# Two gated cross-attention layers, neuron top-k selection and a mixture of experts

A Trainium2 kernel in raw Bass, and a series of changes to it. Each change is traced through the code, then its result is given.

The kernel keeps the 2048 tokens of `x_sb` in SBUF as 16 tiles and runs two attention layers over 8 batches, with top-k neuron selections between them, then routing with a shared feed-forward and 16 experts. Sync issues the DMAs, the tensor engine does matmuls and transposes into the eight PSUM banks of `ps`, the scalar engine evaluates activations and copies out of PSUM, the vector engine does statistics and elementwise work, and GPSIMD builds `kbd` and `Vpad` and the inverse deviations. The SBUF buffers are slices of a few hand-placed regions, and many share bytes at different phases. Order between engines comes from explicit semaphores with counted targets, many of them computed from loop indices. Two-slot buffers such as `hT`, `eo` and `expert_w`, and PSUM banks 4 and 5, alternate by the parity of the unit.

## The inputs

The reference program's inputs, by name, type and shape:

~~~text
x: float32 [8, 256, 256]
ctx_1024: float32 [8, 77, 256]
mask_1x1xSxS2_bk1: bool [1, 1, 256, 77]
g_xattn: float32 [2]
g_ffn: float32 [2]
L0_xattn_Wq: float32 [256, 256]
L0_xattn_bq: float32 [256]
L0_xattn_Wk: float32 [256, 256]
L0_xattn_bk: float32 [256]
L0_xattn_Wv: float32 [256, 256]
L0_xattn_bv: float32 [256]
L0_xattn_Wp: float32 [256, 256]
L0_xattn_bp: float32 [256]
L0_ffn_input_patterns: float32 [2048, 256]
L0_ffn_process_input_weights: float32 [1024, 2048]
L0_ffn_process_values: float32 [1024, 128]
L0_ffn_output_input_weights: float32 [2048, 128]
L0_ffn_output_patterns: float32 [2048, 256]
L1_xattn_Wq: float32 [256, 256]
L1_xattn_bq: float32 [256]
L1_xattn_Wk: float32 [256, 256]
L1_xattn_bk: float32 [256]
L1_xattn_Wv: float32 [256, 256]
L1_xattn_bv: float32 [256]
L1_xattn_Wo: float32 [256, 256]
L1_xattn_bo: float32 [256]
L1_ffn_gate_w: float32 [16, 256]
L1_ffn_Wg: float32 [16, 512, 256]
L1_ffn_Wu: float32 [16, 512, 256]
L1_ffn_Wd: float32 [16, 256, 512]
L1_ffn_Ws_g: float32 [512, 256]
L1_ffn_Ws_u: float32 [512, 256]
L1_ffn_Ws_d: float32 [256, 512]
~~~

## The kernel

This version passes the check below. Parts that the changes do not touch are left out, as marked.

~~~python
from contextlib import ExitStack
import concourse.bass as bass
from concourse import mybir
from concourse.alu_op_type import AluOpType as ALU
ACT = mybir.ActivationFunctionType
AX = mybir.AxisListType.X
F32 = mybir.dt.float32
BF16 = mybir.dt.bfloat16
U16 = mybir.dt.uint16
U8 = mybir.dt.uint8
U32 = mybir.dt.uint32
P = 128
B, S, D = 8, 256, 256
T = B * S
DC = D // P
H, HD, SK = 16, 16, 77
NG, GH = 3, 6
GR = GH * HD
KB = B * SK
NI, NP_, NO, DV = 2048, 1024, 2048, 128
TOP_I, TOP_P, TOP_O = NI // 8, NP_ // 8, NO // 8
E, F, CAP = 16, 512, 32
FC = F // P
EPS = 1e-5
MASKED = -float(2.0 ** 100)
C_ID, C_ONE, C_TRI, C_PAR, C_PW, C_SEL, C_IOTA, C_HM, C_PERM, C_GATE, C_END = (
    0, 128, 256, 384, 448, 464, 472, 504, 510, 606, 610)
def flamingo_kernel(nc, x_d, ctx_d, gates_d, mask_d, maskT_d, const_d, kone_d,
                    ropeA_d, ropeB_d, attn_d, pat_d, piw_d,
                    pv_d, oiw_d, op_d, gate_d, wg_d, wu_d, wd_d, sg_d, su_d, sd_d, out_d):
    with ExitStack() as ctx:
        def sem(name):
            return ctx.enter_context(nc.semaphore(name))
        def region(name, cols):
            whole = ctx.enter_context(nc.sbuf_tensor(name, [P, cols], F32))
            at = [0]
            def take(n, start=None):
                lo = at[0] if start is None else start
                at[0] = lo + n
                assert at[0] <= cols, (name, at[0], cols)
                return whole[:, lo:lo + n]
            return take
        keep = region("keep", 13700)
        x_sb = keep(T // P * D).rearrange("p (t d) -> p t d", d=D)
        xnT_s = keep(DC * T)
        xnT = xnT_s.rearrange("p (c t) -> p c t", c=DC)
        qT = xnT_s[:, 0:2 * NG * S].rearrange("p (s g q) -> p s g q", s=2, g=NG)
        qraw = xnT_s[:, 1536:2304].rearrange("p (g q) -> p g q", g=NG)
# ... lines 49 to 51 left out
        xn = xn_s.rearrange("p (s t d) -> p s t d", s=2, d=D)
        xnT_b = keep(DC * S).rearrange("p (c t) -> p c t", c=DC)
        cst = keep(C_END)
        ident, onesf = cst[:, C_ID:C_ONE], cst[:, C_ONE:C_TRI]
# ... lines 56 to 90 left out
        XT = big(E * DC * S, 2048).rearrange("p (e c t) -> p e c t", e=E, c=DC)
        EO = big(4 * B * D, 0).rearrange("p (g b d) -> p g b d", g=4, b=B)
# ... lines 93 to 96 left out
        V = vp(B * D).rearrange("p (b d) -> p b d", b=B)
        Vpad = vp(2 * H * 32).rearrange("p (s h m) -> p s h m", s=2, h=H)
        PT = vp(H * S).rearrange("p (h q) -> p h q", h=H)
        mpad_s = vp(2 * NG * P)
        mpad = mpad_s.rearrange("p (t g m) -> p t g m", t=2, g=NG)
        GWT = vp(B * 4 * S, 0).rearrange("p (b g t) -> p b g t", b=B, g=4)
        att = region("att", 10600)
        awt = att(2176 + 518)
        wq = awt[:, 0:576].rearrange("p (c g m) -> p c g m", c=DC, g=NG)
        wk = awt[:, 576:1152].rearrange("p (c g m) -> p c g m", c=DC, g=NG)
        wv = awt[:, 1152:1664].rearrange("p (c m) -> p c m", c=DC)
        wp = awt[:, 1664:2176].rearrange("p (c m) -> p c m", c=DC)
        bv, bp, bq, bk = awt[:, 2176:2432], awt[:, 2432:2688], awt[:, 2688:2691], awt[:, 2691:2694]
        ctxT = att(DC * KB).rearrange("p (c n) -> p c n", c=DC)
        kT = att(NG * KB).rearrange("p (g n) -> p g n", g=NG)
        kbd = att(2 * NG * GH * SK).rearrange("p (s h k) -> p s h k", s=2, k=SK)
        rope = att(2 * S)
        ropeA, ropeB = rope[:, 0:S], rope[:, S:2 * S]
        attnT = att(DC * S).rearrange("p (c q) -> p c q", c=DC)
        pat = att(1024).rearrange("p (s j c n) -> p s j c n", s=2, j=2, c=DC)
        ew = att(2 * 3072, 0)
        hgl = att(2 * 512).rearrange("p (f n) -> p f n", f=2)
        eo = att(2 * 2 * D).rearrange("p (s t d) -> p s t d", s=2, d=D)
        GW = att(1024).rearrange("p (t n) -> p t n", t=2)
        G = xn_s.rearrange("p (t n) -> p t n", t=2)
        probs, sc2_s, work, posm = (tk[:, 256 * j:256 * j + 256] for j in range(4))
        sc2 = sc2_s.rearrange("p (t m) -> p t m", t=2)
        posT = wpad_s[:, 0:256].rearrange("p (t m) -> p t m", t=2)
        cum = wpad_s[:, 256:512]
        ps = ctx.enter_context(nc.psum_tensor("ps", [P, 8, 512], F32))
        ps_all = ps[:, :, :]
        def weights(base):
            return (base[:, 0:1024].rearrange("p (c f) -> p c f", c=DC),
                    base[:, 1024:2048].rearrange("p (c f) -> p c f", c=DC),
                    base[:, 2048:3072].rearrange("p (f d) -> p f d", f=FC))
        expert_w = [weights(ew[:, 3072 * s:3072 * s + 3072]) for s in range(2)]
        shared_w = weights(sw)
        x_in, const_in, attn_in, mask_in = sem("x_in"), sem("const_in"), sem("attn_in"), sem("mask_in")
        kone_in, pat_in = sem("kone_in"), [sem("pat_in0"), sem("pat_in1")]
# ... lines 136 to 138 left out
        out_done = sem("out_done")
        cleared, prepared, tanh_done, bqs_done = sem("cleared"), sem("prepared"), sem("tanh_done"), sem("bqs_done")
        stat_done, mv_done, veps_done, rstd_done = sem("stat_done"), sem("mv_done"), sem("veps_done"), sem("rstd_done")
        xn_done, xt_ps, xt_done = sem("xn_done"), sem("xt_ps"), sem("xt_done")
# ... lines 143 to 152 left out
        any_ps, any_done = sem("any_ps"), sem("any_done")
        ia_ps, ia_done = sem("ia_ps"), [sem(f"ia_done{j}") for j in range(4)]
        tk_step, tk_cnt, tk_tot = sem("tk_step"), sem("tk_cnt"), sem("tk_tot")
        pr_ps, pr_copied, pr_cols, pa_done = sem("pr_ps"), sem("pr_copied"), sem("pr_cols"), sem("pa_done")
# ... lines 157 to 165 left out
        block = ctx.enter_context(nc.Block())
        def bslice(b):
            return bass.ds(b * S, S)
        def ktslice(b):
            return bass.ds(b * SK, SK)
        def tiles(b):
            return bass.ds(b * 2, 2)
        def steps(eng, layer, step):
            step(8 * layer, 0, 0, True, False)
            with eng.Fori(0, (B - 2) // 2) as t:
                for j in range(2):
                    b = t * 2 + (1 + j)
                    step(b + 8 * layer, b, (1 + j) % 2, False, False)
            step(8 * layer + B - 1, B - 1, (B - 1) % 2, False, True)
        @block.sync
        def _(sp):
            sp.dma_start(x_sb[:, 0:4, :], x_d.rearrange("(t p) d -> p t d", p=P)[:, 0:4, :]).then_inc(x_in, 16)
            sp.dma_start(cst[:, 0:C_GATE], const_d).then_inc(const_in, 16)
            sp.dma_start(gates, gates_d).then_inc(const_in, 16)
            sp.dma_start(awt, attn_d[0, :, 0:2694]).then_inc(attn_in, 16)
            sp.dma_start(ctxT, ctx_d).then_inc(attn_in, 16)
            for s in range(2):
                sp.dma_start(kbd[GR:P, s, :, :], kone_d).then_inc(kone_in, 16)
            sp.dma_start(x_sb[:, 4:16, :], x_d.rearrange("(t p) d -> p t d", p=P)[:, 4:16, :]).then_inc(x_in, 16)
            sp.dma_start(mask_w, mask_d.rearrange("p t k -> p (t k)")).then_inc(mask_in, 16)
            sp.dma_start(maskT_w, maskT_d).then_inc(mask_in, 16)
            sp.dma_start(ropeA[0:GR, :], ropeA_d).then_inc(mask_in, 16)
            sp.dma_start(ropeB[0:GR, :], ropeB_d).then_inc(mask_in, 16)
            for s in range(2):
                sp.dma_start(pat[:, s], pat_d[s]).then_inc(pat_in[s], 16)
            sp.dma_start(piw, piw_d).then_inc(piw_in, 16)
            sp.dma_start(pvt, pv_d).then_inc(piw_in, 16)
            sp.dma_start(oiw, oiw_d).then_inc(piw_in, 16)
            sp.wait_ge(proj_ps, B)
            sp.wait_ge(x_done, B)
            sp.dma_start(awt, attn_d[1, :, 0:2694]).then_inc(attn_in, 16)
            sp.dma_start(gate, gate_d).then_inc(gate_in, 16)
            with sp.Fori(1, 4) as t:
                for s in range(2):
                    sp.wait_ge(ia_ps, t * 16 + (8 * s - 8))
                    sp.dma_start(pat[:, s], pat_d[t * 2 + s]).then_inc(pat_in[s], 16)
            sp.wait_ge(pr_ps, 1)
            sp.dma_start(opt, op_d).then_inc(op_in, 16)
            sp.wait_ge(x_done, 2 * B)
            for w, d in zip(shared_w, (sg_d, su_d, sd_d)):
                sp.dma_start(w, d).then_inc(sw_in, 16)
            for e in range(2):
                for w, d in zip(expert_w[e], (wg_d, wu_d, wd_d)):
                    sp.dma_start(w, d[e]).then_inc(ew_in[e], 16)
            def expert_traffic(t, q, load):
                s = q % 2
                if load:
                    sp.wait_ge(down_ps, t * 4 + (B + q + 1))
                    for w, d in zip(expert_w[s], (wg_d, wu_d, wd_d)):
                        sp.dma_start(w, d[t * 4 + (q + 2)]).then_inc(ew_in[s], 16)
                sp.wait_ge(down_done, t * 4 + (B + q + 1))
                for g in range(4):
                    sp.dma_start(EO[32 * q:32 * q + 32, t, g::4, :], eo[32 * g:32 * g + 32, s, :, :]
                                 ).then_inc(eo_moved[s], 16)
            with sp.Fori(0, 3) as t:
                for q in range(4):
                    expert_traffic(t, q, True)
            for q in range(4):
                expert_traffic(3, q, q < 2)
            for b in range(B):
                sp.wait_ge(y_done, b + 1)
                sp.dma_start(out_d.rearrange("(t p) d -> p t d", p=P)[:, 2 * b:2 * b + 2, :],
                             x_sb[:, 2 * b:2 * b + 2, :]).then_inc(out_done, 16)
            sp.wait_ge(out_done, 16 * B)
        @block.gpsimd
        def _(pool):
            pool.memset(mhalf, -0.5).then_inc(cleared, 1)
            pool.memset(eps, EPS).then_inc(cleared, 1)
            pool.memset(mpad_s, 0.0).then_inc(cleared, 1)
            pool.memset(Vpad.rearrange("p s h m -> p (s h m)"), 0.0).then_inc(cleared, 1)
            pool.memset(PT.rearrange("p h q -> p (h q)"), 0.0).then_inc(cleared, 1)
            pool.memset(kbd[0:GR].rearrange("p s h k -> p (s h k)"), 0.0).then_inc(cleared, 1)
            pool.memset(wpad_s, 0.0).then_inc(cleared, 1)
            def inv_std(n):
                pool.wait_ge(mv_done, n * 2 + 2)
                pool.tensor_tensor(veps, mv[:, :, 1], eps, ALU.add).then_inc(veps_done, 1)
                pool.wait_ge(veps_done, n + 1)
                pool.tensor_tensor(rstd, veps, mhalf, ALU.pow).then_inc(rstd_done, 1)
            def block_keys(i, b, s, first):
                if not first:
                    pool.wait_ge(pv_ps, i - 1)
                for g in range(NG):
                    ins = pool.tensor_tensor(
                        kbd[0:GR, s, GH * g:GH * g + GH, :],
                        kT[0:GR, g, ktslice(b)].unsqueeze(1).to_broadcast([GR, GH, SK]),
                        hmask[0:GR, :].unsqueeze(2).to_broadcast([GR, GH, SK]), ALU.mult)
                for a in range(2):
                    ins = pool.tensor_copy(
                        Vpad[0:SK, s].rearrange("p (h a) m -> p h a m", a=2)[:, :, a, HD * a:HD * a + HD],
                        V[0:SK, bass.ds(b, 1), :].rearrange("p o (h a m) -> p (o h) a m", a=2, m=HD)[:, :, a, :])
                ins.then_inc(kbd_done, 1)
            def rotary_a(b):
                pool.wait_ge(q_raw, b + 1)
                pool.tensor_tensor(qrot[0:GR], qraw[0:GR], ropeA[0:GR].unsqueeze(1).to_broadcast([GR, NG, S]),
                                   ALU.mult).then_inc(q_mulA, 1)
            pool.wait_ge(cleared, 7)
            for layer in range(2):
                inv_std(16 * layer)
                if layer == 0:
                    pool.wait_ge(const_in, 32)
                if layer == 1:
                    for j in range(6):
                        g, nh = divmod(j, 2)
                        pool.wait_ge(k_raw, j + 1)
                        pool.tensor_tensor(
                            kT[0:GR, g, 308 * nh:308 * nh + 308].rearrange("p (b k) -> p b k", k=SK),
                            kraw[0:GR, g, 308 * nh:308 * nh + 308].rearrange("p (b k) -> p b k", k=SK),
                            ropeA[0:GR, 0:SK].unsqueeze(1).to_broadcast([GR, 4, SK]), ALU.mult).then_inc(k_mulA, 1)
                pool.wait_ge(kT_done, 6 * (layer + 1))
                pool.wait_ge(v_done, B * (layer + 1))
                block_keys(8 * layer, 0, 0, layer == 0)
                if layer == 1:
                    rotary_a(0)
                def step(i, b, s, first, last, layer=layer):
                    if last:
                        return
                    inv_std(i + (8 * layer + 1))
                    block_keys(i + 1, b + 1, 1 - s, False)
                    if layer == 1:
                        rotary_a(b + 1)
                steps(pool, layer, step)
                with pool.Fori(0, B) as b:
                    inv_std(b + (16 * layer + 8))
        @block.scalar
        def _(act):
            act.wait_ge(const_in, 32)
            act.activation(tg, gates, ACT.Tanh).then_inc(tanh_done, 1)
            def copy_xt(n, out, bank=2):
                act.wait_ge(xt_ps, n + 1)
                act.activation(out, ps[:, bank, :].rearrange("p (c t) -> p c t", c=DC), ACT.Copy
                               ).then_inc(xt_done, 1)
            def q_out(i, s, layer):
                act.wait_ge(q_ps, i + 1)
                if layer == 0:
                    act.wait_ge(bqs_done, 1)
                for g in range(NG):
                    src = ps[0:GR, 1 + g // 2, S * (g % 2):S * (g % 2) + S]
                    if layer == 0:
                        ins = act.activation(qT[0:GR, s, g, :], src, ACT.Identity, bias=bqs[0:GR, g:g + 1],
                                             scale=-0.25)
                    else:
                        ins = act.activation(qraw[0:GR, g, :], src, ACT.Identity, bias=bq[0:GR, g:g + 1], scale=1.0)
                ins.then_inc(q_done if layer == 0 else q_raw, 1)
            for layer in range(2):
                act.wait_ge(attn_in, 32 + 16 * layer)
                for j in range(6):
                    g, nh = divmod(j, 2)
                    act.wait_ge(k_ps, 6 * layer + j + 1)
                    dst = (kT if layer == 0 else kraw)[0:GR, g, 308 * nh:308 * nh + 308]
                    act.activation(dst, ps[0:GR, 1 + j, 0:308], ACT.Identity, bias=bk[0:GR, g:g + 1], scale=1.0
                                   ).then_inc(kT_done if layer == 0 else k_raw, 1)
                copy_xt(16 * layer, xnT_b)
                q_out(8 * layer, 0, layer)
                def step(i, b, s, first, last, layer=layer):
                    if not last:
                        copy_xt(i + (8 * layer + 1), xnT_b)
                    for t in range(2):
                        act.wait_ge(mT_ps, i * 2 + (t + 1))
# ... lines 329 to 346 left out
                with act.Fori(0, 4) as t:
                    for u in range(4):
                        for g in range(4):
                            ch = t * 4 + u
                            act.wait_ge(ia_ps, t * 16 + (4 * u + g + 1))
                            for h in range(2):
                                part = ps[:, 3 + g, S * h:S * h + S]
                                ins = act.activation(part, part, ACT.Gelu,
                                                     accum_out=acts[:, bass.ds(ch * 8 + (2 * g + h), 1)])
                            ins.then_inc(ia_done[g], 1)
                act.wait_ge(pr_ps, 1)
                act.activation(pcp, ps[:, 2:4, :].rearrange("p a n -> p (a n)"), ACT.Copy).then_inc(pr_copied, 1)
# ... lines 359 to 366 left out
            for b in range(B):
                copy_xt(24 + b, xnT[:, :, bslice(b)], bank=1 + b % 2)
            act.wait_ge(rt_dve, 2)
            act.activation(probs, probs, ACT.Exp).then_inc(rt_act, 1)
# ... lines 371 to 379 left out
            def gelus(u):
                for f in range(2):
                    act.wait_ge(gu_ps, u * 2 + (f + 1))
                    act.activation(hgl[:, f, :], ps[:, 2 * f, :], ACT.Gelu).then_inc(gelu_done, 1)
            def expert_out(u, s, reused):
                act.wait_ge(down_ps, u + 1)
                if reused is not None:
                    act.wait_ge(eo_moved[s], reused)
                act.activation(eo[:, s], ps[:, 4 + s, :].rearrange("p (t d) -> p t d", t=2), ACT.Copy
                               ).then_inc(down_done, 1)
            with act.Fori(0, B) as b:
                gelus(b)
            with act.Fori(0, 4) as t:
                for q in range(4):
                    u = t * 4 + (B + q)
                    gelus(u)
                    if q > 0:
                        expert_out(u - 1, (q - 1) % 2, t * 128 + 64 * ((q - 1) // 2))
                expert_out(u, 1, t * 128 + 64)
        @block.tensor
        def _(pe):
            def mm(out, lhsT, rhs, start=True, stop=True):
                return pe.matmul(out, lhsT, rhs, start=start, stop=stop, skip_group_check=True)
            def transpose_xn(n, src, bank=2):
                pe.wait_ge(xn_done, n * 2 + 2)
                for c in range(DC):
                    for t in range(2):
                        at = (c * 2 + t) * P
                        ins = pe.transpose(ps[:, bank, at:at + P], src[:, t, P * c:P * c + P], ident)
                ins.then_inc(xt_ps, 1)
            def project_q(i, n):
                pe.wait_ge(xt_done, n + 1)
                for g in range(NG):
                    out = ps[0:GR, 1 + g // 2, S * (g % 2):S * (g % 2) + S]
                    for c in range(DC):
                        ins = mm(out, wq[:, c, g, :], xnT_b[:, c, :], c == 0, c == DC - 1)
                ins.then_inc(q_ps, 1)
            def swap_pairs(b):
                pe.wait_ge(q_raw, b + 1)
                for g in range(NG):
                    ins = mm(ps[0:GR, 1 + g // 2, S * (g % 2):S * (g % 2) + S], perm[0:GR, :], qraw[0:GR, g, :])
                ins.then_inc(q_perm, 1)
            def project_out(i):
                pe.wait_ge(attn_done, i + 1)
                for t in range(2):
                    for c in range(DC):
                        ins = mm(ps[:, 1, D * t:D * t + D], attnT[:, c, P * t:P * t + P], wp[:, c, :],
                                 c == 0, c == DC - 1)
                ins.then_inc(proj_ps, 1)
            pe.wait_ge(const_in, 32)
            for layer in range(2):
# ... lines 431 to 439 left out
                for b in range(B):
                    bank = 7 if b % 2 == 0 else 0
                    if b >= 2:
                        pe.wait_ge(v_done, 8 * layer + b - 1)
# ... lines 444 to 447 left out
                if layer == 1:
                    for j in range(6):
                        g, nh = divmod(j, 2)
                        pe.wait_ge(k_raw, j + 1)
                        mm(ps[0:GR, 1 + j, 0:308], perm[0:GR, :], kraw[0:GR, g, 308 * nh:308 * nh + 308]
                           ).then_inc(k_perm, 1)
                    pe.wait_ge(prepared, 6)
                    pe.wait_ge(v_done, 8 * layer + 7)
                    mm(ps[:, 7, 0:S], ones_b[0:SK, :], seen[0:SK, :]).then_inc(any_ps, 1)
# ... lines 457 to 462 left out
                pe.wait_ge(v_done, 8 * layer + 8)
                pe.wait_ge(prepared, 6)
                pe.wait_ge(kone_in, 32)
                pe.wait_ge(cleared, 7)
                def step(i, b, s, first, last, layer=layer):
                    n = i + 8 * layer
                    def row_scores(t):
                        for g in range(NG):
                            bank = (3, 4, 5)[g] if t == 0 else (6, 7, 0)[g]
                            out = ps[:, bank, 0:GH * SK]
                            ins = mm(out, qT[0:GR, s, g, P * t:P * t + P],
                                     kbd[0:GR, s, GH * g:GH * g + GH, :].rearrange("p h k -> p (h k)"),
                                     True, layer == 0)
                            if layer == 1:
                                ins = mm(out.rearrange("p (h k) -> p h k", k=SK), ident_b,
                                         maskb[:, t, 0:SK].unsqueeze(1).to_broadcast([P, GH, SK]), False, True)
                        ins.then_inc(rowmax_ps, 1)
# ... lines 480 to 496 left out
                    def key_scores(k):
                        for m in range(4):
                            h = 4 * k + m
                            out = ps[0:SK, 3 + 2 * (k % 2) + m // 2, S * (m % 2):S * (m % 2) + S]
                            ins = mm(out, kbd[:, s, h, :], qT[:, s, h // GH, :], True, layer == 0)
                            if layer == 1:
                                ins = mm(out, ident_b[:, 0:SK], maskTb, False, True)
                        ins.then_inc(score_ps, 1)
                    pe.wait_ge(mT_done, i * 2 + 2)
# ... lines 506 to 508 left out
                    key_scores(2)
                    if layer == 1 and not last:
                        swap_pairs(b + 1)
                    pe.wait_ge(exp_done, i * 4 + 2)
                    key_scores(3)
                    for c in range(DC):
                        pe.wait_ge(exp_done, i * 4 + (2 * c + 2))
                        for a in range(2):
                            for bank, den in ((7, False), (0, True)):
                                for j in range(4):
                                    h = 8 * c + 2 * j + a
                                    lhsT = par[:, a, :] if den else Vpad[:, s, h, :]
                                    ins = mm(ps[32 * j:32 * j + 32, bank, S * c:S * c + S], lhsT, PT[:, h, :],
                                             a == 0, a == 1)
                    ins.then_inc(pv_ps, 1)
                    if last:
                        project_out(i)
                steps(pe, layer, step)
                if layer == 1:
                    break
                with pe.Fori(0, B // 2) as t:
                    for j in range(2):
                        b = t * 2 + j
                        pe.wait_ge(xt_done, b + 7)
                        if j == 0:
                            pe.wait_ge(x_done, B)
                        transpose_xn(b + 8, xn[:, j], bank=1 + j)
                pe.wait_ge(xt_done, 2 * B)
                with pe.Fori(0, 4) as t:
                    for u in range(4):
                        if u % 2 == 0:
                            pe.wait_ge(pat_in[u // 2], t * 16 + 16)
                        for g in range(4):
                            pe.wait_ge(ia_done[g], t * 4 + u)
                            for c in range(DC):
                                ins = mm(ps[:, 3 + g, :], pat[:, u // 2, u % 2, c, :], xnT[:, c, 512 * g:512 * g + 512],
                                         c == 0, c == DC - 1)
                            ins.then_inc(ia_ps, 1)
                def top_k(j, chunks):
                    base = (0, 36, 71)[j]
                    with pe.Fori(0, 16) as it:
                        pe.wait_ge(tk_cnt, it + (base + 1))
                        mm(ps[:, 7, 0:8], ones_b, cntb).then_inc(tk_tot, 1)
                    pe.wait_ge(tk_cnt, base + 17)
                    mm(ps[:, 7, 0:8], ones_b, cntb).then_inc(tk_tot, 1)
                    with pe.Fori(0, 16) as it:
                        pe.wait_ge(tk_cnt, it + (base + 18))
                        mm(ps[:, 7, 0:8], ones_b, cntb).then_inc(tk_tot, 1)
                    pe.wait_ge(tk_cnt, base + 34)
                    mm(ps[:, 7, 0:8], ones_b, cntb).then_inc(tk_tot, 1)
                    pe.wait_ge(tk_cnt, base + 35)
                    n = 8 * chunks
                    mm(ps[:, 7, 0:n], tri_b, eqb[:, 0:n], True, False)
                    for d in range(1, chunks):
                        ins = mm(ps[:, 7, 8 * d:n], ones_b, eqb[:, 0:n - 8 * d], False, d == chunks - 1)
                    ins.then_inc(tk_tot, 1)
                top_k(0, 16)
# ... lines 566 to 606 left out
            for b in range(B):
# ... lines 608 to 611 left out
                for t in range(2):
                    for c in range(DC):
                        ins = mm(ps[:, 6, E * (2 * b + t):E * (2 * b + t) + E],
                                 xnT[:, c, P * (2 * b + t):P * (2 * b + t) + P], gate[:, c, :], c == 0, c == DC - 1)
            ins.then_inc(rt_pe, 1)
            pe.wait_ge(rt_dve, 5)
# ... lines 618 to 624 left out
            for b in range(B):
# ... lines 626 to 628 left out
                for c in range(DC):
                    for t in range(2):
                        ins = mm(ps[:, c, :], xn_all[:, 2 * b + t, P * c:P * c + P], G[:, t, :], t == 0, t == 1)
                    ins.then_inc(disp_ps, 1)
                pe.wait_ge(gw_done, 2 * b + 2)
                if b >= 1:
                    pe.wait_ge(gwt_done, b)
# ... lines 636 to 639 left out
                ins.then_inc(gwt_ps, 1)
            pe.wait_ge(disp_done, DC * B)
            pe.wait_ge(gwt_done, B)
            def gate_up(u, f, w, rhs, first=False):
                if not first:
                    pe.wait_ge(h_done, u * 2 + (f - 1))
                for bank, m in ((2 * f, w[0]), (2 * f + 1, w[1])):
                    for a in range(2):
                        at = P * (2 * f + a)
                        for c in range(DC):
                            ins = mm(ps[:, bank, S * a:S * a + S], m[:, c, at:at + P], rhs(c), c == 0, c == DC - 1)
                ins.then_inc(gu_ps, 1)
            def down(u, s, w, wait_bank):
                pe.wait_ge(h_done, u * 2 + 2)
                if wait_bank:
                    pe.wait_ge(down_done, u - 1)
                for t in range(2):
                    for f in range(FC):
                        ins = mm(ps[:, 4 + s, D * t:D * t + D], hT[:, s, f, P * t:P * t + P], w[2][:, f, :],
                                 f == 0, f == FC - 1)
                ins.then_inc(down_ps, 1)
            pe.wait_ge(sw_in, 48)
            with pe.Fori(0, B // 2) as t:
                for s in range(2):
                    u = t * 2 + s
                    def rhs(c, u=u):
                        return xnT[:, c, bslice(u)]
                    if s == 1:
                        gate_up(u, 0, shared_w, rhs)
                    else:
                        pe.wait_ge(h_done, t * 4)
                        gate_up(u, 0, shared_w, rhs, True)
                    gate_up(u, 1, shared_w, rhs)
                    pe.wait_ge(down_done, t * 2)
                    down(u, s, shared_w, False)
            with pe.Fori(0, 4) as t:
                for q in range(4):
                    s = q % 2
                    u = t * 4 + (B + q)
                    pe.wait_ge(ew_in[s], t * 96 + 48 * (q // 2 + 1))
                    def rhs(c, q=q):
                        return XT[:, t * 4 + q, c, :]
                    gate_up(u, 0, expert_w[s], rhs)
                    if q > 0:
                        down(u - 1, 1 - s, expert_w[1 - s], True)
                    gate_up(u, 1, expert_w[s], rhs)
                down(u, 1, expert_w[1], True)
            for s in range(2):
                pe.wait_ge(eo_moved[s], 64 * E // 2)
            pe.wait_ge(down_done, B + E)
            for b in range(B):
                if b >= 2:
                    pe.wait_ge(y_done, b - 1)
                for t in range(2):
                    for g in range(4):
                        ins = mm(ps[:, 6 + b % 2, D * t:D * t + D], GWT[:, b, g, P * t:P * t + P], EO[:, g, b, :],
                                 g == 0, g == 3)
                ins.then_inc(comb_ps, 1)
        @block.vector
        def _(dve):
            dve.wait_ge(const_in, 32)
            dve.tensor_copy(ones_b, onesf).then_inc(prepared, 1)
            dve.tensor_copy(tri_b, cst[:, C_TRI:C_PAR]).then_inc(prepared, 1)
            dve.tensor_copy(ident_b, ident).then_inc(prepared, 1)
            def stats(n, b):
                for t in range(2):
                    dve.bn_stats(bn[:, t, :], x_sb[:, b * 2 + t, :]).then_inc(stat_done, 1)
                dve.wait_ge(stat_done, n * 2 + 2)
                dve.memset(scrap, 0.0)
                for t in range(2):
                    dve.bn_aggr(mv[:, t, :], bn[:, t, :]).then_inc(mv_done, 1)
            def normalise(n, b, out):
                dve.wait_ge(rstd_done, n + 1)
                for t in range(2):
                    dve.tensor_scalar(out[:, t, :], x_sb[:, b * 2 + t, :], mv[:, t, 0:1], rstd[:, t:t + 1],
                                      ALU.subtract, ALU.mult).then_inc(xn_done, 1)
            def add_projection(i, b, layer):
                dve.wait_ge(proj_ps, i + 1)
                dve.tensor_tensor(ytmp.rearrange("p (t d) -> p t d", t=2),
                                  ps[:, 1, :].rearrange("p (t d) -> p t d", t=2),
                                  bp.unsqueeze(1).to_broadcast([P, 2, D]), ALU.add).then_inc(bias_done, 1)
                dve.wait_ge(bias_done, i + 1)
                xt = x_sb[:, tiles(b), :]
                dve.scalar_tensor_tensor(out=xt, in0=ytmp.rearrange("p (t d) -> p t d", t=2),
                                         scalar=tg[:, layer:layer + 1], in1=xt, op0=ALU.mult, op1=ALU.add
                                         ).then_inc(x_done, 1)
            def rotary_b(i, b, s):
                dve.wait_ge(q_perm, b + 1)
                dve.tensor_tensor(qT[0:GR, s], ps_all[0:GR, 1:3, :].rearrange("p a n -> p (a n)")[:, 0:NG * S]
                                  .rearrange("p (g q) -> p g q", g=NG),
                                  ropeB[0:GR].unsqueeze(1).to_broadcast([GR, NG, S]), ALU.mult).then_inc(q_mulB, 1)
                dve.wait_ge(q_mulA, b + 1)
                dve.wait_ge(q_mulB, b + 1)
                dve.tensor_tensor(qT[0:GR, s], qT[0:GR, s], qrot[0:GR], ALU.add).then_inc(q_done, 1)
            for layer in range(2):
# ... lines 735 to 737 left out
                if layer == 0:
                    dve.tensor_scalar(bqs[0:GR], bq[0:GR], -0.25, None, ALU.mult).then_inc(bqs_done, 1)
                else:
                    dve.wait_ge(x2_done, B)
                stats(16 * layer, 0)
# ... lines 743 to 745 left out
                for b in range(B):
                    dve.wait_ge(v_ps, 8 * layer + b + 1)
                    dve.tensor_tensor(V[0:SK, b, :], ps[0:SK, 7 if b % 2 == 0 else 0, 0:D], bv[0:SK], ALU.add
                                      ).then_inc(v_done, 1)
                normalise(16 * layer, 0, xn[:, 0])
                if layer == 0:
                    dve.wait_ge(mask_in, 64)
                    dve.tensor_scalar(maskb[:, :, 0:SK], mask_u[:, :, 0:SK], MASKED, None, ALU.mult).then_inc(prepared, 1)
                    dve.tensor_scalar(maskTb, maskT_u, MASKED, None, ALU.mult).then_inc(prepared, 1)
                    dve.tensor_scalar(seen, maskT_u, -1.0, 1.0, ALU.mult, ALU.add).then_inc(prepared, 1)
                else:
                    for j in range(6):
# ... lines 758 to 768 left out
                    dve.wait_ge(any_ps, 1)
                    dve.tensor_scalar(anyv, ps[:, 7, 0:S], 1.0, None, ALU.min).then_inc(any_done, 1)
                    rotary_b(8, 0, 0)
                def step(i, b, s, first, last, layer=layer):
                    n = i + 8 * layer
                    if not last:
                        stats(n + 1, b + 1)
                    def row_max(t, banks):
                        lo, g0 = banks
                        k = len(range(g0, NG)) if t == 0 else (2 if g0 == 0 else 1)
                        src = ps[:, lo:lo + k, 0:GH * SK].rearrange("p g (h k) -> p g h k", k=SK)
                        return dve.tensor_reduce(mpad[:, t, g0:g0 + k, GR:GR + GH], src, AX, ALU.max, negate=True)
# ... lines 781 to 809 left out
                stats(8, 0)
                def next_norm(b, j, last=False):
                    dve.wait_ge(xt_ps, b + 7)
                    normalise(b + 8, b, xn[:, j])
                    if not last:
                        stats(b + 9, b + 1)
# ... lines 816 to 821 left out
                def link(ins):
                    count[0] += 1
                    ins.then_inc(tk_step, 1)
                    dve.wait_ge(tk_step, count[0])
# ... lines 826 to 828 left out
                    def per_batch(a):
                        return a.unsqueeze(1).to_broadcast([P, chunks, 8])
                    def chunked(a):
                        return a.rearrange("p (c b) -> p c b", b=8)
                    def count_up(src):
                        with nc.allow_low_precision(reason="counts up to 16 are exact in bfloat16"):
                            dve.tensor_reduce(cntb, src.rearrange("p (c b) -> p b c", b=8), AX, ALU.add
                                              ).then_inc(tk_cnt, 1)
# ... lines 837 to 886 left out
                for g in range(4):
                    dve.wait_ge(ia_done[g], 16)
                link(dve.tensor_scalar(acts, acts, 1.0 / S, None, ALU.mult))
                top_k(0, acts, 16, TOP_I, selm)
# ... lines 891 to 899 left out
                dve.wait_ge(sm_dve, 2)
                dve.tensor_scalar(mxd[0:8, :], ident[0:8, 0:8], mx8[0:8, 0:1], None, ALU.mult).then_inc(sm_dve, 1)
                dve.wait_ge(sm_pe, 2)
                g64, s64 = gtm[:, 0:64].rearrange(chunk8, b=8), selm[:, 0:64].rearrange(chunk8, b=8)
# ... lines 904 to 934 left out
            def route(ins):
                count[0] += 1
                ins.then_inc(rt_dve, 1)
                dve.wait_ge(rt_dve, count[0])
# ... lines 939 to 953 left out
            for _ in range(CAP // 8):
                route(dve.max(mx8, work))
                route(dve.match_replace(work, mx8, work, -1.0))
            route(dve.tensor_scalar(work, work, 0.0, None, ALU.is_lt))
            route(dve.memset(probs, 1.0))
            route(dve.tensor_tensor_scan(cum, probs, work, 0.0, ALU.mult, ALU.add))
            route(dve.tensor_tensor(posm, cum, work, ALU.mult))
            dve.wait_ge(rt_pe, 3)
            route(dve.tensor_copy(posT, ps[:, 7, 0:S].rearrange("p (t m) -> p t m", t=2)))
            for b in range(B):
                for t in range(2):
                    if b >= 1:
                        dve.wait_ge(disp_ps, DC * b)
                        dve.wait_ge(gw_done, 2 * b)
                    dve.tensor_tensor(G[:, t].rearrange("p (e s) -> p e s", e=E),
                                      iota.unsqueeze(1).to_broadcast([P, E, 32]),
                                      posT[:, t, E * b:E * b + E].unsqueeze(2).to_broadcast([P, E, 32]), ALU.is_equal
                                      ).then_inc(g_done, 1)
                for t in range(2):
                    dve.wait_ge(g_done, 2 * b + t + 1)
                    if b >= 1:
                        dve.wait_ge(gwt_ps, b)
                    dve.tensor_tensor(GW[:, t].rearrange("p (e s) -> p e s", e=E),
                                      G[:, t].rearrange("p (e s) -> p e s", e=E),
                                      sc2[:, t, E * b:E * b + E].unsqueeze(2).to_broadcast([P, E, 32]), ALU.mult
                                      ).then_inc(gw_done, 1)
            def gated(u, s):
                for f in range(2):
                    dve.wait_ge(gelu_done, u * 2 + (f + 1))
                    dve.tensor_tensor(hT[:, s, 2 * f:2 * f + 2, :].rearrange("p f n -> p (f n)"), hgl[:, f, :],
                                      ps[:, 2 * f + 1, :], ALU.mult).then_inc(h_done, 1)
            with dve.Fori(0, B // 2) as t:
                for s in range(2):
                    u = t * 2 + s
# ... lines 988 to 990 left out
                    dve.scalar_tensor_tensor(out=xt, in0=ps[:, 4 + s, :].rearrange("p (t d) -> p t d", t=2),
                                             scalar=tg[:, 3:4], in1=xt, op0=ALU.mult, op1=ALU.add
                                             ).then_inc(down_done, 1)
            with dve.Fori(0, E // 2) as t:
                for s in range(2):
                    gated(t * 2 + (B + s), s)
# ... lines 997 to 1001 left out
def kernel(**inputs):
    import numpy as np
    from concourse import bacc
    from concourse.bass_utils import run_bass_kernel_spmd
    a = {k: np.asarray(v) for k, v in inputs.items()}
    f32 = np.float32
    def halves(w):
        return np.ascontiguousarray(w.reshape(DC, P, -1).transpose(1, 0, 2))
    def grouped(w):
        return np.pad(w, ((0, 0), (0, NG * GR - D)))
    def attention(wq, bq, wk, bk, wv, bv, wo, bo):
        cols = [halves(grouped(wq.T)).reshape(P, -1), halves(grouped(wk.T)).reshape(P, -1),
                halves(wv.T).reshape(P, -1), halves(wo.T).reshape(P, -1),
                np.broadcast_to(bv, (P, D)), np.broadcast_to(bo, (P, D))]
        for b in (bq, bk):
            cols.append(np.pad(np.pad(b, (0, NG * GR - D)).reshape(NG, GR).T, ((0, P - GR), (0, 0))))
        return np.concatenate(cols, axis=1)
# ... lines 1019 to 1073 left out
    args = [nc.dram_tensor(k, v.shape, mybir.dt.from_np(v.dtype), kind="ExternalInput").ap()
            for k, v in arrays.items()]
    out = nc.dram_tensor("out_x", [T, D], F32, kind="ExternalOutput").ap()
# ... lines 1077 to 1080 left out
~~~

## The check

Each version is built for the chip and then run in the instruction-level simulator with its race detector on. The run must end, and the outputs must be finite and agree with the reference within bounds. A version can fail by a data race (a PSUM bank conflict among them), a semaphore race, a deadlock, NaN or inf, wrong values, a read of memory that it has not written, or a refusal by the build. The simulator fills memory that was never written with NaN and refuses most reads of bytes that still belong to an earlier tile.

## Change 1, to the kernel above

~~~diff
--- before.py
+++ after.py
@@ -964,7 +964,6 @@
                 for t in range(2):
                     if b >= 1:
                         dve.wait_ge(disp_ps, DC * b)
-                        dve.wait_ge(gw_done, 2 * b)
                     dve.tensor_tensor(G[:, t].rearrange("p (e s) -> p e s", e=E),
                                       iota.unsqueeze(1).to_broadcast([P, E, 32]),
                                       posT[:, t, E * b:E * b + E].unsqueeze(2).to_broadcast([P, E, 32]), ALU.is_equal
~~~

The change removes the wait on `gw_done` that the vector engine made, for `b >= 1`, before it rewrote `G[:, t]`. Two things are to be checked: whether the `GW` multiplies of batch `b - 1` have finished reading `G` when batch `b` overwrites it, and whether the remaining `disp_ps` wait at `DC * b` covers every tensor-engine read of the old `G`.

For batch `b` the vector engine's `is_equal` writes `G[:, t]` and increments `g_done`. The multiply after it reads `G[:, t]`, writes `GW[:, t]` and increments `gw_done`. At `b = 1`, `t = 0`, the one wait left before the write is `dve.wait_ge(disp_ps, DC * b)`, a target of 2. `disp_ps` rises in the tensor engine's `c` loop, and that engine's own `pe.wait_ge(gw_done, 2 * b + 2)` stands behind the loop. So `disp_ps` can be 2 while `gw_done` is 0, and batch 0's multiply has no semaphore path to the rewrite of `G[:, 0]`.

The tensor engine's reads are covered: each of the DC = 2 groups reads both halves of `G` before its increment.

The two vector instructions share a queue, but the Trainium skill's page "VectorE: DVE Perf Modes" says the DRAIN between them is no data fence. The hazard it measured is read-after-write between consecutive ops; here a write follows a read, with the `GW[:, 1]` multiply between. What breaks is the check's race rule, on `G[:, 0]`.

Verdict: it fails with a data race.

Result: the version failed with a data race.

~~~text
RaceCondition: Single-core race (core 0)
WRITE(keep) without proper synchronization with prior op READ(keep) which is DVE instruction #910, but this WRITE is only synchronized with DVE instructions through #909.
Prior Instruction I-4529 : DVE TensorTensor wait:S[g_done]>=1 out=[dt.float32@att_set+8192:[[10600, 128], [1, 512]]] in=[dt.float32@keep_set+8192:[[13700, 128], [1, 512]], dt.float32@keep_set+10946:[[13700, 128], [1, 16], [0, 32]]] op=AluOpType.mult  update:S[gw_done]++1
Current Instruction I-4533 : DVE TensorTensor wait:S[disp_ps]>=2 out=[dt.float32@keep_set+8192:[[13700, 128], [1, 512]]] in=[dt.float32@keep_set+10200:[[13700, 128], [0, 16], [1, 32]], dt.float32@keep_set+11926:[[13700, 128], [1, 16], [0, 32]]] op=AluOpType.is_equal  update:S[g_done]++1
~~~

## Change 2, to the kernel above

~~~diff
--- before.py
+++ after.py
@@ -704,8 +704,8 @@
             def stats(n, b):
                 for t in range(2):
                     dve.bn_stats(bn[:, t, :], x_sb[:, b * 2 + t, :]).then_inc(stat_done, 1)
+                dve.wait_ge(prepared, 1)
                 dve.wait_ge(stat_done, n * 2 + 2)
-                dve.memset(scrap, 0.0)
                 for t in range(2):
                     dve.bn_aggr(mv[:, t, :], bn[:, t, :]).then_inc(mv_done, 1)
             def normalise(n, b, out):
~~~

In `stats` the change removes the `memset` of `scrap` that stood between the `stat_done` wait and `bn_aggr`, and adds a wait for `prepared` at 1 before the `stat_done` wait. Two things are to be checked: whether the `stat_done` wait by itself orders each `bn_aggr` after the `bn_stats` writes to `bn`, and whether `prepared` reaches 1 without depending on anything behind the first `stats` call.

Each `stats` call issues two `bn_stats`, and each adds 1 to `stat_done`. The calls take consecutive `n`: `stats(16 * layer, 0)` gives 0, `stats(n + 1, b + 1)` gives 1 to 7, then `stats(8, 0)` and `stats(b + 9, b + 1)` continue. Up to call `n` only 2n + 2 increments exist, so `dve.wait_ge(stat_done, n * 2 + 2)` passes only when both writes to `bn` have completed. For a same-engine read-after-write, the Trainium skill's page "VectorE: DVE Perf Modes" names a semaphore or an intervening op as sufficient. The `memset` was such an op; the semaphore stays. `bn_aggr` reads `bn` and writes `mv`, so `scrap` is none of its operands.

`prepared` first rises at `dve.tensor_copy(ones_b, onesf).then_inc(prepared, 1)`, on the same queue and ahead of the layer loop that calls `stats`. That copy waits only for `const_in` at 32, which two sync DMAs supply at 16 each with no wait before them. Target 1 therefore depends on nothing behind the first `stats`, and later calls find it already met.

Verdict: it passes the check.

Result: the version passed the check.

## Change 3, to the kernel above

~~~diff
--- before.py
+++ after.py
@@ -246,8 +246,8 @@
                 pool.tensor_tensor(veps, mv[:, :, 1], eps, ALU.add).then_inc(veps_done, 1)
                 pool.wait_ge(veps_done, n + 1)
                 pool.tensor_tensor(rstd, veps, mhalf, ALU.pow).then_inc(rstd_done, 1)
-            def block_keys(i, b, s, first):
-                if not first:
+            def block_keys(i, b, s, free):
+                if not free:
                     pool.wait_ge(pv_ps, i - 1)
                 for g in range(NG):
                     ins = pool.tensor_tensor(
@@ -285,7 +285,7 @@
                     if last:
                         return
                     inv_std(i + (8 * layer + 1))
-                    block_keys(i + 1, b + 1, 1 - s, False)
+                    block_keys(i + 1, b + 1, 1 - s, first and layer == 0)
                     if layer == 1:
                         rotary_a(b + 1)
                 steps(pool, layer, step)
@@ -389,7 +389,7 @@
                                ).then_inc(down_done, 1)
             with act.Fori(0, B) as b:
                 gelus(b)
-            with act.Fori(0, 4) as t:
+            def four_experts(t, first):
                 for q in range(4):
                     u = t * 4 + (B + q)
                     gelus(u)
~~~

The change lets `block_keys` skip its `pv_ps` wait in the first step of layer 0, and replaces the scalar engine's `with act.Fori(0, 4) as t:` header by `def four_experts(t, first):`. Two things are to be checked: whether the scalar engine issues `gelus` and `expert_out` for all `E` experts, and whether the skipped `pv_ps` wait guards no pending read of `kbd` or `Vpad`.

After the change `gelus(b)` runs in `with act.Fori(0, B) as b:` for units 0 to 7, two activations each, so `gelu_done` reaches 16. The expert code is now the body of `four_experts`, a name local to the scalar engine's function. Its `def` is the last statement there: `@block.tensor` follows `expert_out(u, 1, t * 128 + 64)`. A body that is never called issues nothing, so none of the E = 16 experts gets a `gelus` or an `expert_out`.

The `pv_ps` place is harmless. In layer 0's first step the call is `block_keys(1, 1, 1, True)`, and the skipped target was 1 - 1 = 0.

The stall then closes. The tensor engine issues both `gate_up` calls of unit 8, whose targets 15 and 16 on `h_done` are met. The vector engine's `gated` for unit 8 waits for `gelu_done` at 17 and stops at 16. `h_done` stays 16, so `gate_up(9, 0)` waits for 17 and `down(8)` behind it is never issued. `down_ps` stays 8 while sync waits for 9. The scalar engine has no work left, and the run deadlocks.

Verdict: it deadlocks.

Result: the version deadlocked.

~~~text
DeadlockException: Deadlock detected!
simulate(): machine quiescent with 6 timeline(s) still parked — deadlock:
  The program has branches, so an instruction said to be still to come may never run.
  Core 0: DVE is stuck at I-4603 (TensorTensor, kernel.py:983): gelu_done (Sem189) is 16 and must be >= 17. Everything found on this core that adds to it has run; ACT I-1369 (Activation, kernel.py:383) is the last in program order.
  Core 0: ACT is stuck at I-4644 (EventSemaphore): barrier_Pool_Activation_PE_DVE_SP_release (Sem97) is 0 and must be >= 1. PL I-4653 (EventSemaphore) would add 4, but comes 1 instruction after I-4652, where PL is stuck.
[cut]
~~~
